# A change to a kernel

A Trainium2 kernel in Tile for eight cores. Each change is traced through the code before it is run; then its result is given, and at the end why.

## The inputs

From the reference program:

~~~python
kernel_name = 'mk_conv_seq_d1_conv_nchw512_abba49'
_drawn_inputs = setup_float32
def setup_float32(seed: int = 0):
    np.random.seed(seed)
    _w = jnp.asarray
    def _rec_inputs():
        import jax
        import jax.numpy as jnp
        _gk = jax.random.key(0)
        x = 7.22e-05 + 1 * jax.random.normal(jax.random.fold_in(_gk, 1), (16, 512, 32, 32), jnp.float32)
        return x
    x = _rec_inputs()
    def _L0_conv_setup():
        import jax, jax.numpy as jnp
        import numpy as np
        import math
        B, C, H, W = (16, 512, 32, 32)
        GROUPS = 32
        EPS = 1e-05
        def group_norm(x, w, b):
            Bx, Cx, Hx, Wx = x.shape
            xg = x.reshape(Bx, GROUPS, Cx // GROUPS, Hx, Wx)
            mean = xg.mean(axis=(2, 3, 4), keepdims=True)
            var = xg.var(axis=(2, 3, 4), keepdims=True)
            xg = (xg - mean) * jax.lax.rsqrt(var + EPS)
            xn = xg.reshape(Bx, Cx, Hx, Wx)
            return xn * w[None, :, None, None] + b[None, :, None, None]
        key = jax.random.key(0)
        ks = jax.random.split(key, 4)
        x = jax.random.normal(ks[0], (B, C, H, W), dtype=jnp.float32)
        gn_w = jnp.ones((C,), dtype=jnp.float32)
        gn_b = jnp.zeros((C,), dtype=jnp.float32)
        qkv_w = jax.random.normal(ks[1], (3 * C, C), dtype=jnp.float32) * (1.0 / math.sqrt(C))
        qkv_b = jnp.zeros((3 * C,), dtype=jnp.float32)
        out_w = jax.random.normal(ks[2], (C, C), dtype=jnp.float32) * (1.0 / math.sqrt(C))
        out_b = jnp.zeros((C,), dtype=jnp.float32)
        return {'x': x, 'gn_w': gn_w, 'gn_b': gn_b, 'qkv_w': qkv_w, 'qkv_b': qkv_b, 'out_w': out_w, 'out_b': out_b}
    _L0_conv_all = _L0_conv_setup()
    _L0_conv_in = {k: v for k, v in _L0_conv_all.items() if k in ('gn_w', 'gn_b', 'qkv_w', 'qkv_b', 'out_w', 'out_b', )}
    del _L0_conv_all
    return {
        "x": x,
        "L0_conv_gn_w": _L0_conv_in["gn_w"],
        "L0_conv_gn_b": _L0_conv_in["gn_b"],
        "L0_conv_qkv_w": _L0_conv_in["qkv_w"],
        "L0_conv_qkv_b": _L0_conv_in["qkv_b"],
        "L0_conv_out_w": _L0_conv_in["out_w"],
        "L0_conv_out_b": _L0_conv_in["out_b"],
    }
def setup_float32(seed=0):
    import zlib
    import numpy as np
    out = dict(_drawn_inputs(seed))
    spreads = {'L0_conv_gn_w': (1.0, 0.6),
     'L0_conv_gn_b': (0.0, 0.1),
     'L0_conv_qkv_b': (0.0, 0.1),
     'L0_conv_out_b': (0.0, 0.1)}
    factors = {}
    for name, (base, spread) in spreads.items():
        noise = np.random.default_rng([zlib.crc32(name.encode()), seed]).standard_normal(out[name].shape)
        drawn = base * np.exp(spread * noise) if base else spread * noise
        out[name] = jnp.asarray(drawn.astype(out[name].dtype))
    for name, factor in factors.items():
        out[name] = (out[name] * factor).astype(out[name].dtype)
    return out
def setup_inputs():
    return {k: jnp.asarray(v).astype(jnp.bfloat16) for k, v in setup_float32(0).items()}
~~~

## The kernel

This version passes the check below.

~~~python
import math
import concourse.bass as bass
import concourse.tile as tile
from concourse import mybir
from concourse.libnrt import get_dma_mask_from_physical, logical_to_physical_core_id
BF = mybir.dt.bfloat16
F32 = mybir.dt.float32
I32 = mybir.dt.int32
ACT = mybir.ActivationFunctionType
ALU = mybir.AluOpType
AX = mybir.AxisListType
ET = mybir.EngineType
P = 128
C = 512
N = 1024
KT = 4
NT = 8
EPS = 1e-5
SCALE = 1.0 / math.sqrt(512.0)
SUM_LO = 1e-18
SUM_HI = 1e18
SEGS = [[(0, 512), (512, 512)], [(0, 512), (512, 256), (768, 256)]]
def input_shard_spec():
    axes = ("core_a", "core_b", "hbm")
    return {"x": (axes, None, None, None), "L0_conv_out_w": (axes, None)}
def kernel(tc, ins, outs):
    nc = tc.nc
    x, gn_w, gn_b = ins["x"], ins["L0_conv_gn_w"], ins["L0_conv_gn_b"]
    qkv_w, qkv_b = ins["L0_conv_qkv_w"], ins["L0_conv_qkv_b"]
    out_w, out_b = ins["L0_conv_out_w"], ins["L0_conv_out_b"]
    out = outs[0]
    groups = [list(range(8))]
    out_v = out[:, :, :, :].rearrange("(r t) c h w -> t r c (h w)", t=2)
    mm = nc.tensor.matmul
    rounds = [(0, ct, 0, N) for ct in range(KT)]
    rounds += [(1, ct, n0, nl) for n0, nl in SEGS[1] for ct in range(KT)]
    NR = len(rounds)
    with (
        tc.sbuf_pool(name="const", bufs=1) as cp,
        tc.sbuf_pool(name="work", bufs=1) as wp,
        tc.sbuf_pool(name="tmp", bufs=3) as tp,
        tc.sbuf_pool(name="small", bufs=4) as sp,
        tc.psum_pool(name="pS", bufs=3) as ps_s,
        tc.psum_pool(name="pA", bufs=3) as ps_acc,
        tc.psum_pool(name="pX", bufs=2) as ps_safe,
        tc.tile_pool(name="dram", bufs=1, space=bass.MemoryType.DRAM) as dp,
    ):
        land_d = dp.tile([4, 8, P, N], BF, name="land_d", addr_space="Local")
        land_s = cp.tile([P, KT, 7, N], BF, name="land_s")
        wall = cp.tile([P, 8, 258], BF, name="wall")
        def land(r, rank):
            b, ct, n0, nl = rounds[r]
            return land_d[ct, rank] if b == 0 else land_s[:, ct, rank - 1, n0 : n0 + nl]
        def acc():
            return ps_acc.tile([P, 512], F32, name="acc")
        def sps():
            return ps_s.tile([P, 512], F32, name="S")
        def aux():
            return ps_safe.tile([P, 512], F32, name="X")
        wqk = wp.tile([P, 4, 2, C], BF, name="hw", bufs=2)
        wq, wk = (wqk[:, 2 * q : 2 * q + 2].rearrange("p a b c -> p (a b) c") for q in range(2))
        wv = wp.tile([P, KT, C], BF, name="wv")
        wor = cp.tile([64, C], BF, name="wor")
        xs = [cp.tile([P, KT, N], BF, name=f"x{b}") for b in range(2)]
        x_d = [x[b].rearrange("(k p) h w -> p k (h w)", p=P) for b in range(2)]
        vg = cp.tile([8, P], BF, name="vg")
        vb = cp.tile([16, P], BF, name="vb")
        with tc.manual_schedule(engines={ET.SP, ET.Activation, ET.Pool}):
            nc.gpsimd.dma_start(vg[0:4, :], gn_w[:].rearrange("(k p) -> k p", p=P))
            nc.gpsimd.dma_start(vg[4:8, :], gn_b[:].rearrange("(k p) -> k p", p=P))
            nc.gpsimd.dma_start(vb[0:12, :], qkv_b[:].rearrange("(k p) -> k p", p=P))
            nc.gpsimd.dma_start(vb[12:16, :], out_b[:].rearrange("(k p) -> k p", p=P))
            def load_w(k):
                nc.sync.dma_start(wq[:, k, :], qkv_w[k * P : (k + 1) * P, :])
                nc.sync.dma_start(wk[:, k, :], qkv_w[C + k * P : C + (k + 1) * P, :])
            nc.sync.dma_start(xs[0][:, 0, :], x_d[0][:, 0, :])
            nc.scalar.dma_start(xs[0][:, 1, :], x_d[0][:, 1, :])
            nc.sync.dma_start(xs[0][:, 2, :], x_d[0][:, 2, :])
            load_w(0)
            nc.sync.dma_start(xs[0][:, 3, :], x_d[0][:, 3, :])
            nc.sync.dma_start(wor[:], out_w[:, :])
            for k in range(1, KT):
                load_w(k)
            for k2 in range(2):
                nc.sync.dma_start(xs[1][:, 2 * k2 : 2 * k2 + 2, :], x_d[1][:, 2 * k2 : 2 * k2 + 2, :])
            nc.sync.dma_start(wv[:], qkv_w[2 * C : 3 * C, :].rearrange("(k p) c -> p k c", p=P))
        warm = cp.tile([P, 512], BF, name="warm")
        nc.vector.memset(warm[:], 0.0)
        epst = cp.tile([P, 1], F32, name="epst")
        nc.vector.memset(epst[:], EPS)
        mhalf = cp.tile([P, KT], F32, name="mhalf")
        nc.vector.memset(mhalf[:], -0.5)
        ident = cp.tile([P, P], BF, name="ident")
        nc.gpsimd.memset(ident[:], 0.0)
        nc.gpsimd.affine_select(
            out=ident[:], in_=ident[:], compare_op=ALU.not_equal, fill=1.0,
            base=0, pattern=[[-1, P]], channel_multiplier=1,
        )
        ones = cp.tile([P, P], BF, name="ones")
        nc.gpsimd.memset(ones[:], 1.0)
        gavg = cp.tile([P, P], F32, name="gavg")
        nc.gpsimd.memset(gavg[:], 1.0 / 16.0)
        g3 = gavg[:].rearrange("p (g j) -> p g j", j=16)
        nc.gpsimd.affine_select(
            out=g3, in_=g3, compare_op=ALU.is_ge, fill=0.0,
            base=0, pattern=[[-16, 8], [0, 16]], channel_multiplier=1,
        )
        nc.gpsimd.affine_select(
            out=g3, in_=g3, compare_op=ALU.is_ge, fill=0.0,
            base=15, pattern=[[16, 8], [0, 16]], channel_multiplier=-1,
        )
        hs = [cp.tile([P, KT, N], BF, name=f"h{b}") for b in range(2)]
        msb = cp.tile([P, KT, C], BF, name="msb")
        kb = cp.tile([P, KT], F32, name="kb")
        vt = cp.tile([P, 8], F32, name="vt")
        vbt = cp.tile([P, 16], F32, name="vbt")
        bqv = cp.tile([P, 16], BF, name="bqv")
        wot = cp.tile([P, KT, 2, 64], BF, name="wot")
        wps = cp.tile([P, 258], BF, name="wps")
        ob = cp.tile([P, KT], F32, name="ob")
        def warm_pe(n):
            pw = acc()
            for _ in range(n):
                mm(pw[:], warm[:, 0:P], warm[:], start=True, stop=True)
        def load_gn_vecs():
            pv = aux()
            mm(pv[:, 0:8], vg[:], ident[0:8, 0:8], start=True, stop=True)
            nc.scalar.copy(vt[:], pv[:, 0:8])
        def transpose_wo():
            pt = aux()
            mm(pt[:, 256:272], vb[:], ident[0:16, 0:16], start=True, stop=True)
            for i in range(KT):
                mm(pt[:, i * 64 : (i + 1) * 64], wor[:, i * P : (i + 1) * P], ident[0:64, 0:64], start=True, stop=True)
            nc.scalar.copy(bqv[:], pt[:, 256:272])
            nc.scalar.copy(vbt[:], pt[:, 256:272])
            for q in range(2):
                nc.scalar.copy(wot[:, :, q, :], pt[:, 0:256].rearrange("p (i c) -> p i c", i=KT))
        def gn_stats(b, on_act=(), shared=()):
            sq = sp.tile([P, KT + 1, 2], F32, name="sq")
            def act_sums(col, k, lo, hi):
                for s, f, scale in ((0, ACT.Identity, 1.0 / N), (1, ACT.Square, 1.0 / math.sqrt(N))):
                    junk = sp.tile([P, N], BF, name="ab", bufs=1)
                    nc.scalar.activation(junk[:, lo:hi], xs[b][:, k, lo:hi], f, scale=scale, accum_out=sq[:, col, s : s + 1])
            for k in range(KT):
                if k in on_act:
                    act_sums(k, k, 0, N)
                    continue
                if k in shared:
                    act_sums(KT, k, 512, N)
                n = 1 if k in shared else 2
                st = sp.tile([P, 2, 6], F32, name="bst")
                for i in range(n):
                    nc.vector.bn_stats(st[:, i, :], xs[b][:, k, i * 512 : (i + 1) * 512])
                nc.vector.bn_aggr(sq[:, k, :], st[:, 0:n, :].rearrange("p a s -> p (a s)"))
                nc.vector.scalar_tensor_tensor(sq[:, k, 1:2], sq[:, k, 0:1], sq[:, k, 0:1], sq[:, k, 1:2], ALU.mult, ALU.add)
                if k in shared:
                    nc.vector.scalar_tensor_tensor(sq[:, k, :], sq[:, k, :], 0.5, sq[:, KT, :], ALU.mult, ALU.add)
            return sq
        def gn_groups(sq):
            pg = aux()
            mm(pg[:, 0:8], gavg[:], sq[:, 0:KT, :].rearrange("p k s -> p (k s)"), start=True, stop=True)
            return pg[:, 0:8].rearrange("p (k s) -> p s k", s=2)
        def gn_factors(g, on_act):
            v = sp.tile([P, 6, KT], F32, name="gnv")
            nc.vector.tensor_copy(v[:, 0, :], g[:, 0, :])
            nc.vector.tensor_tensor(v[:, 1, :], v[:, 0, :], v[:, 0, :], ALU.mult)
            nc.vector.tensor_tensor(v[:, 2, :], g[:, 1, :], v[:, 1, :], ALU.subtract)
            nc.vector.tensor_scalar(v[:, 2, :], v[:, 2, :], 0.0, EPS, ALU.max, ALU.add)
            if on_act:
                nc.scalar.activation(v[:, 1, :], v[:, 2, :], ACT.Sqrt)
            else:
                nc.gpsimd.tensor_tensor(v[:, 3, :], v[:, 2, :], mhalf[:], ALU.pow)
            nc.vector.tensor_tensor(v[:, 0, :], v[:, 0, :], vt[:, 0:4], ALU.mult)
            if on_act:
                nc.vector.reciprocal(v[:, 3, :], v[:, 1, :])
            nc.vector.tensor_tensor(v[:, 5, :], v[:, 0, :], v[:, 3, :], ALU.mult)
            nc.vector.tensor_tensor(v[:, 4, :], v[:, 3, :], vt[:, 0:4], ALU.mult)
            nc.vector.tensor_tensor(v[:, 5, :], v[:, 5, :], vt[:, 4:8], ALU.subtract)
            return v
        def gn_apply(b, v, k, lo, hi):
            nc.vector.tensor_scalar(hs[b][:, k, lo:hi], xs[b][:, k, lo:hi], v[:, 4, k : k + 1], v[:, 5, k : k + 1], ALU.mult, ALU.subtract)
        def prep_m(pms, kjs):
            for k, j in kjs:
                mm(pms[j][:], wq[:, k, j * P : (j + 1) * P], wk[:, k, :], start=k == 0, stop=k == KT - 1)
        def evac_m(pms):
            for j in range(KT):
                nc.scalar.copy(msb[:, j, :], pms[j][:])
        def prep_kb():
            pk = aux()
            for j in range(KT):
                for k in range(KT):
                    mm(pk[:, j : j + 1], wk[:, k, j * P : (j + 1) * P], bqv[:, k : k + 1], start=k == 0, stop=k == KT - 1)
            nc.scalar.copy(kb[:], pk[:, 0:KT])
        def prep_out_slice():
            pm = aux()
            for j in range(KT):
                for k in range(KT):
                    mm(pm[:, j * 64 : (j + 1) * 64], wv[:, k, j * P : (j + 1) * P], wot[:, k, 0, :], start=k == 0, stop=k == KT - 1)
            for k in range(KT):
                mm(pm[:, 256:257], wot[:, k, :, :].rearrange("p q c -> p (q c)"), bqv[:, 8 + k : 9 + k], start=k == 0, stop=k == KT - 1)
            nc.scalar.copy(wps[:, 0:257], pm[:, 0:257])
            c32 = sp.tile([P, 1], F32, name="c32")
            nc.scalar.copy(c32[:], pm[:, 256:257])
            nc.scalar.activation(wps[:, 257:258], wps[:, 256:257], ACT.Identity, bias=c32[:], scale=-1.0)
        def gather_out(cc):
            cc.remote_dma_broadcast_einops(wall[:], wps[:], remote_sem=cc.sems[NR], repeat="R p f -> S p R f")
            cc.wait_inc(cc.sems[NR], 16, acquire=[wall[:]])
        def out_bias():
            for q in range(2):
                part = slice(q * 64, q * 64 + 64)
                hi, lo = (wall[part, :, c].rearrange("p (k q) -> p k q", q=2)[:, :, q] for c in (256, 257))
                nc.vector.tensor_tensor(ob[part, :], lo, vbt[part, 12:16], ALU.add)
                nc.vector.tensor_tensor(ob[part, :], ob[part, :], hi, ALU.add)
        t_t = [wp.tile([P, KT, N], BF, name="t", bufs=2) for b in range(2)]
        v_t = [wp.tile([P, KT, 2 * C], BF, name="v") for b in range(2)]
        at_t = [[wp.tile([P, NT, 512], BF, name=f"at{hf}") for hf in range(2)] for b in range(2)]
        rr_t = [[wp.tile([P, 512], F32, name=f"rr{hf}") for hf in range(2)] for b in range(2)]
        def at_ap(b, n0, nl, i):
            hf, o = divmod(n0, 512)
            return at_t[b][hf][:, i, o : o + nl]
        def rr_ap(b, n0, nl):
            hf, o = divmod(n0, 512)
            return rr_t[b][hf][:, o : o + nl]
        def t_proj(b, hf, pts, hook=None):
            order = [(k, j) for k in range(KT) for j in range(KT)] if b == 0 and hf == 0 else [(k, j) for j in range(KT) for k in range(KT)]
            for k, j in order:
                mm(pts[j][:], msb[:, k, j * P : (j + 1) * P], hs[b][:, k, hf * 512 : (hf + 1) * 512], start=k == 0, stop=k == KT - 1)
                if hook is not None:
                    hook(k, j)
            for j in range(KT):
                nc.scalar.activation(t_t[b][:, j, hf * 512 : (hf + 1) * 512], pts[j][:], ACT.Identity, bias=kb[:, j : j + 1])
        hw_t = [wp.tile([P, 4, 2, 512], BF, name="hw", bufs=2) for b in range(2)]
        ww = wp.tile([P, 4, 4, P], BF, name="wv")
        def left_sums(b):
            h, s = hs[b], hw_t[b]
            sub = ALU.subtract
            nc.gpsimd.tensor_tensor(s[:, 0], h[:, 0:2, 512:N], h[:, 2:4, 512:N], ALU.add)
            nc.gpsimd.tensor_tensor(s[:, 1], s[:, 0], h[:, 0:2, 0:512], sub)
            nc.gpsimd.tensor_tensor(s[:, 2], h[:, 0:2, 0:512], h[:, 0:2, 512:N], sub)
            nc.gpsimd.tensor_tensor(s[:, 3], h[:, 2:4, 0:512], s[:, 1], sub)
        def right_sums(tt, d, b11, b12, b21, b22):
            sub = ALU.subtract
            tt(d[:, 0], b12, b11, sub)
            tt(d[:, 1], b22, d[:, 0], sub)
            tt(d[:, 2], b22, b12, sub)
            tt(d[:, 3], b21, d[:, 1], sub)
        def right_sums_w():
            right_sums(nc.gpsimd.tensor_tensor, ww, wall[:, 0:4, 0:P], wall[:, 4:8, 0:P], wall[:, 0:4, P:256], wall[:, 4:8, P:256])
        def v_proj(b, i):
            h, s = hs[b], hw_t[b]
            lo, hi = slice(i * P, (i + 1) * P), slice(512 + i * P, 512 + (i + 1) * P)
            ae, fg, bb, cd = sps(), acc(), acc(), sps()
            def prod(dst, l, r):
                for k in range(2):
                    mm(dst, l(k), r(k), start=k == 0, stop=k == 1)
            def w(half, k0):
                return lambda k: wall[:, half * 4 : half * 4 + 4, (k0 + k) * 64 : (k0 + k + 1) * 64]
            def t(q):
                return lambda k: ww[:, q, :, k * 64 : (k + 1) * 64]
            def left(q):
                return lambda k: s[:, q, k, lo]
            prod(ae[:, 0:256], lambda k: h[:, k, lo], w(0, 0))
            prod(ae[:, 256:512], left(0), t(0))
            c = tp.tile([P, 512], F32, name="ae", bufs=2)
            nc.scalar.copy(c[:], ae[:])
            prod(fg[:, 0:256], left(1), t(1))
            prod(fg[:, 256:512], left(2), t(2))
            prod(bb[:, 0:256], lambda k: h[:, 2 + k, lo], w(0, 2))
            prod(cd[:, 0:256], left(3), w(1, 2))
            prod(cd[:, 256:512], lambda k: h[:, 2 + k, hi], t(3))
            def combine(before=None):
                u2 = tp.tile([P, 256], F32, name="u2", bufs=2)
                u = tp.tile([P, 512], F32, name="tm")
                v, add = v_t[b], ALU.add
                nc.vector.tensor_tensor(u2[:], fg[:, 0:256], c[:, 0:256], add)
                nc.gpsimd.tensor_tensor(u[:, 0:256], u2[:], c[:, 256:512], add)
                if before is not None:
                    before()
                nc.vector.tensor_tensor(v[:, i, 0:256], bb[:, 0:256], c[:, 0:256], add)
                nc.vector.tensor_tensor(u[:, 256:512], fg[:, 256:512], u2[:], add)
                nc.gpsimd.tensor_tensor(v[:, i, 768:1024], u[:, 256:512], c[:, 256:512], add)
                return lambda: nc.vector.tensor_tensor(v[:, i, 256:768], cd[:], u[:], add)
            return combine
        class Scores:
            def __init__(self, b, n0, nl, short=False):
                self.seg, self.short = (b, n0, nl), short
                self.parts = []
            def tiles(self, lo, hi, hook=None):
                b, n0, nl = self.seg
                sums = self.parts
                for i in range(lo, hi):
                    pS = sps()
                    for k in range(KT):
                        mm(pS[:, 0:nl], hs[b][:, k, i * P : (i + 1) * P], t_t[b][:, k, n0 : n0 + nl], start=k == 0, stop=k == KT - 1)
                    nc.scalar.activation(at_ap(b, n0, nl, i), pS[:, 0:nl], ACT.Exp, scale=SCALE)
                    if i % 2 and not (self.short and i == NT - 1):
                        s = tp.tile([P, 512], BF, name="s1")
                        nc.vector.tensor_tensor(s[:, 0:nl], at_ap(b, n0, nl, i - 1), at_ap(b, n0, nl, i), ALU.add)
                        sums.append(s)
                    if i % 4 == 3 and not (self.short and i == NT - 1):
                        s = tp.tile([P, 512], BF, name="s2")
                        nc.vector.tensor_tensor(s[:, 0:nl], sums[-2][:, 0:nl], sums[-1][:, 0:nl], ALU.add)
                        sums[-2:] = [s]
                    if hook is not None:
                        hook(i)
            def sums(self):
                b, n0, nl = self.seg
                if self.short:
                    return self.parts + [at_ap(b, n0, nl, NT - 2), at_ap(b, n0, nl, NT - 1)]
                s = tp.tile([P, 512], BF, name="s3", bufs=2)
                nc.vector.tensor_tensor(s[:, 0:nl], self.parts[0][:, 0:nl], self.parts[1][:, 0:nl], ALU.add)
                return [s]
        def scores(b, n0, nl, hook=None, short=False):
            sc = Scores(b, n0, nl, short)
            sc.tiles(0, NT, hook)
            return sc.sums()
        class RowSums:
            def __init__(self, segs):
                self.segs = segs
                self.nb = sum(nl for _, nl in segs) // P
                self.bad = sp.tile([P, 8], BF, name="bad")
                self.at = 0
                self.dg = None
                self.spread_done = []
            def add_parts(self, pf, parts, lo, hi, nj):
                for j in range(nj):
                    for i in range(lo, hi):
                        mm(pf[:, j : j + 1], parts[i][:, j * P : (j + 1) * P], ones[:, 0:1], start=i + j == 0, stop=i == len(parts) - 1 and j == nj - 1)
            def sums(self, b, n0, nl, parts, recip=False, pf=None, done=0):
                nj = nl // P
                pf = aux() if pf is None else pf
                self.add_parts(pf, parts, done, len(parts), nj)
                if recip:
                    self.r = sp.tile([P, 4], F32, name="r")
                    nc.vector.reciprocal(self.r[:, 0:nj], pf[:, 0:nj])
                c = sp.tile([P, 4], F32, name="c")
                nc.vector.tensor_scalar(c[:, 0:nj], pf[:, 0:nj], SUM_HI, SUM_LO, ALU.min, ALU.max)
                nc.vector.tensor_tensor(self.bad[:, self.at : self.at + nj], c[:, 0:nj], pf[:, 0:nj], ALU.not_equal)
                self.at += nj
                self.cur = (b, n0, nl)
            def direct(self, s):
                b, n0, nl = self.cur
                pr = aux()
                mm(pr[:, 0:nl], ones[:], s[:, 0:nl], start=True, stop=True)
                nc.vector.reciprocal(rr_ap(b, n0, nl), pr[:, 0:nl])
                self.spread_done.append((n0, nl))
            def through_dram(self):
                b, n0, nl = self.cur
                rd = dp.tile([1, 512], F32, name=f"rd{b}_{n0}", addr_space="Local")
                nc.sync.dma_start(out=rd[0, :].rearrange("(j p) -> p j", p=P), in_=self.r[:])
                nc.sync.dma_start(out=rr_ap(b, n0, nl), in_=rd[0, :].partition_broadcast(P))
                self.spread_done.append((n0, nl))
            def inverse(self, between=()):
                b, n0, nl = self.cur
                nj = nl // P
                self.dg = tp.tile([P, 2, 256], BF, name="dgr", bufs=2)
                r = self.r
                hi = sp.tile([P, 4], BF, name="rhi")
                nc.vector.tensor_copy(hi[:, 0:nj], r[:, 0:nj])
                lo = sp.tile([P, 4], F32, name="rlo")
                nc.vector.tensor_tensor(lo[:, 0:nj], r[:, 0:nj], hi[:, 0:nj], ALU.subtract)
                for step in between:
                    step()
                for q, v in enumerate((r, lo)):
                    for j in range(nj):
                        nc.scalar.mul(self.dg[:, q, j * P : (j + 1) * P], ident[:], v[:, j : j + 1])
            def set_one(self, b, s=None):
                if s is not None:
                    nc.vector.memset(s[:], 1.0 / P)
                for n0, nl in self.spread_done:
                    nc.vector.memset(rr_ap(b, n0, nl), 1.0)
                if self.dg is not None:
                    nl = self.cur[2]
                    for j in range(nl // P):
                        nc.vector.tensor_copy(self.dg[:, 0, j * P : (j + 1) * P], ident[:])
                    nc.vector.memset(self.dg[:, 1, 0:nl], 0.0)
            def spread(self):
                b, n0, nl = self.cur
                self.spread_done.append((n0, nl))
                pr = aux()
                for q in range(2):
                    mm(pr[:, 0:nl], ones[:], self.dg[:, q, 0:nl], start=q == 0, stop=q == 1)
                nc.scalar.copy(rr_ap(b, n0, nl), pr[:, 0:nl])
                self.dg = None
            def count(self):
                pc = aux()
                mm(pc[0:1, 0 : self.nb], ones[:, 0:1], self.bad[:, 0 : self.nb], start=True, stop=True)
                fi = sp.tile([1, 1], I32, name="fi")
                with nc.allow_low_precision("a count of at most 1024"):
                    nc.vector.tensor_reduce(fi[:], pc[0:1, 0 : self.nb], axis=AX.X, op=ALU.add)
                self.fi = fi
        def safe_softmax(b, n0, nl):
            for m0 in range(n0, n0 + nl, P):
                hf, o = divmod(m0, 512)
                at = at_t[b][hf]
                pS = [ps_safe.tile([P, 512], F32, name="X") for _ in range(2)]
                mx = sp.tile([P, 8], F32, name="mx")
                for mh in range(2):
                    for k in range(KT):
                        mm(pS[mh][:], t_t[b][:, k, m0 : m0 + P], hs[b][:, k, mh * 512 : (mh + 1) * 512], start=k == 0, stop=k == KT - 1)
                    nc.vector.reduce_max(mx[:, mh : mh + 1], pS[mh][:], axis=AX.X)
                nc.vector.tensor_tensor(mx[:, 2:3], mx[:, 0:1], mx[:, 1:2], ALU.max)
                nc.vector.tensor_scalar(mx[:, 3:4], mx[:, 2:3], -SCALE, None, ALU.mult)
                ab = sp.tile([P, N], BF, name="ab", bufs=1)
                for mh in range(2):
                    nc.scalar.activation(ab[:, mh * 512 : (mh + 1) * 512], pS[mh][:], ACT.Exp, bias=mx[:, 3:4], scale=SCALE, accum_out=mx[:, 4 + mh : 5 + mh])
                nc.vector.tensor_tensor(mx[:, 6:7], mx[:, 4:5], mx[:, 5:6], ALU.add)
                nc.vector.reciprocal(mx[:, 7:8], mx[:, 6:7])
                dg = sp.tile([P, P], BF, name="dg", bufs=1)
                nc.vector.tensor_scalar(dg[:], ident[:], mx[:, 7:8], None, ALU.mult)
                for q in range(2):
                    pt = ps_safe.tile([P, 512], F32, name="X")
                    for j in range(4):
                        mb = q * 4 + j
                        mm(pt[:, j * P : (j + 1) * P], ab[:, mb * P : (mb + 1) * P], dg[:], start=True, stop=True)
                    nc.vector.tensor_copy(at[:, q * 4 : (q + 1) * 4, o : o + P], pt[:].rearrange("p (j n) -> p j n", j=4))
        def guarded(b, g, redo=(), s=None):
            rv = nc.values_load(
                g.fi[:], engines=[ET.PE, ET.Activation, ET.DVE], min_val=0, max_val=1 << 20,
                skip_runtime_bounds_check_because="only compared with zero",
            )
            with tc.If(rv > 0):
                for n0, nl in g.segs:
                    safe_softmax(b, n0, nl)
                g.set_one(b, s)
                for ct, po in redo:
                    av_mm(b, ct, *g.segs[0], po)
        def n_arrive(r):
            root = logical_to_physical_core_id(0)
            return sum(
                bin(get_dma_mask_from_physical(logical_to_physical_core_id(s), root)).count("1")
                for s in range(1, 8)
            )
        def flush(cc, r):
            b, ct, n0, nl = rounds[r]
            src = land_d[ct, 1:8] if b == 0 else land_s[:, ct, :, n0 : n0 + nl]
            cc.wait_inc(cc.sems[r], n_arrive(r), acquire=[src])
            dst = out_v[b, 1:8, ct * P : (ct + 1) * P, n0 : n0 + nl]
            if b == 1:
                dst = dst.rearrange("r c n -> c r n")
            nc.sync.dma_start(dst, src)
        sent = []
        def send(cc, os, local=None):
            rs = [len(sent) + i for i in range(len(os))]
            sent.extend(rs)
            for arm in tc.SwitchCoreId([ET.Pool, ET.SP], n=128):
                rank = arm.logical % 8
                root = logical_to_physical_core_id(arm.logical - rank)
                if rank == 0:
                    cc.wait_entry_barrier(synchronizes=[land_d[0]])
                    for r, o in zip(rs, os):
                        b, ct, n0, nl = rounds[r]
                        nc.gpsimd.dma_start(out_v[b, 0, ct * P : (ct + 1) * P, n0 : n0 + nl], o[:])
                        flush(cc, r)
                    continue
                mask = get_dma_mask_from_physical(arm.pa.phys, root)
                for r, o in zip(rs, os):
                    cc.remote_dma(
                        land(r, rank), o[:], remote_sem=cc.sems[r],
                        pid=root % 8, routing_id=arm.pa.rid,
                        dma_engine_mask=mask, local_sem=local,
                    )
                if local is not None:
                    cc.wait_inc(
                        local, len(os) * bin(mask).count("1"),
                        acquire_for_writing=[o[:] for o in os], block_collective=True,
                    )
        def av_mm(b, ct, n0, nl, po=None, hooks=None):
            po = acc() if po is None else po
            for i, k in enumerate((0, 4, 1, 5, 2, 6, 3, 7)):
                mm(po[:, 0:nl], v_t[b][:, k % 4, k // 4 * C + ct * P : k // 4 * C + (ct + 1) * P], at_ap(b, n0, nl, k), start=i == 0, stop=i == NT - 1)
                if hooks and i in hooks:
                    hooks[i]()
            return po
        def av_scale(b, n0, nl, po):
            tm = tp.tile([P, 512], F32, name="tm")
            nc.vector.tensor_tensor(tm[:, 0:nl], po[:, 0:nl], rr_ap(b, n0, nl), ALU.mult)
            return tm
        def av_add(b, ct, n0, nl, tm, o_ap):
            nc.vector.scalar_tensor_tensor(o_ap, tm[:, 0:nl], ob[:, ct : ct + 1], xs[b][:, ct, n0 : n0 + nl], ALU.add, ALU.add)
        def av_out(b, ct, n0, nl, po, o_ap):
            av_add(b, ct, n0, nl, av_scale(b, n0, nl, po), o_ap)
        with (
            tc.collective(replica_groups=groups, shared_outs=[land_d[:], land_s[:], wall[:]], sems=NR + 2) as cc,
            tc.manual_schedule(engines={ET.PE, ET.Activation, ET.DVE}),
        ):
            dummy = sp.tile([P, 2], F32, name="dummy")
            nc.scalar.activation(dummy[:, 0:1], epst[:], ACT.Sqrt)
            warm_pe(12)
            sq = gn_stats(0, on_act=(1,), shared=(3,))
            pms = [sps(), sps(), sps(), acc()]
            kjs = [(k, j) for k in range(KT) for j in range(KT)]
            prep_m(pms, kjs[0:4])
            load_gn_vecs()
            transpose_wo()
            prep_m(pms, kjs[4:7])
            v = gn_factors(gn_groups(sq), True)
            prep_m(pms, kjs[7:])
            for lo in (0, 512):
                for k in range(KT):
                    gn_apply(0, v, k, lo, lo + 512)
            evac_m(pms)
            nc.scalar.activation(dummy[:, 1:2], epst[:], ACT.Exp)
            def hook_t(k, j):
                if (k, j) == (2, 3):
                    prep_kb()
            t_proj(0, 0, [acc(), acc(), sps(), sps()], hook_t)
            prep_out_slice()
            gather_out(cc)
            t_proj(0, 1, [sps(), acc(), acc(), acc()])
            sq = gn_stats(1)
            v = gn_factors(gn_groups(sq), False)
            for k in range(KT):
                gn_apply(1, v, k, 0, N)
            left_sums(0)
            right_sums_w()
            left_sums(1)
            (a0, a1), (b0, b1, b2) = SEGS
            g0 = RowSums(SEGS[0])
            s_a0 = scores(0, *a0)
            def hook_a(i):
                if i == 1:
                    g0.sums(0, *a0, s_a0, True)
                    g0.through_dram()
            s_a1 = Scores(0, *a1)
            s_a1.tiles(0, NT, hook_a)
            last = None
            for i in range(KT):
                if i == 1:
                    s_a1 = s_a1.sums()
                last = v_proj(0, i)(last)
                if i == 1:
                    g0.sums(0, *a1, s_a1, True)
                if i == 2:
                    g0.count()
                    g0.through_dram()
            last()
            out_bias()
            t_proj(1, 0, [acc(), acc(), acc(), sps()])
            guarded(0, g0)
            t_proj(1, 1, [acc(), acc(), acc(), sps()])
            for ct in range(KT):
                o = cp.tile([P, N], BF, name=f"o0_{ct}")
                for n0, nl in SEGS[0]:
                    av_out(0, ct, n0, nl, av_mm(0, ct, n0, nl), o[:, n0 : n0 + nl])
                send(cc, [o])
            def out1(seg, ct, po):
                n0, nl = seg
                o = cp.tile([P, nl], BF, name=f"o1_{n0}_{ct}")
                av_out(1, ct, n0, nl, po, o[:])
                send(cc, [o])
            g1, g2, g3 = (RowSums([seg]) for seg in SEGS[1])
            s_b0 = Scores(1, *b0)
            s_b0.tiles(0, NT)
            last = None
            for i in range(KT):
                if i == 1:
                    s_b0 = s_b0.sums()
                combine = v_proj(1, i)
                if i == 3:
                    guarded(1, g1, s=s_b0[0])
                last = combine(last)
                if i == 1:
                    g1.sums(1, *b0, s_b0)
                if i == 2:
                    g1.count()
            last()
            g1.direct(s_b0[0])
            for ct in range(3):
                out1(b0, ct, av_mm(1, ct, *b0))
            s_b1 = scores(1, *b1, short=True)
            po = av_mm(1, 3, *b0, hooks={2: lambda: g2.sums(1, *b1, s_b1, True), 4: g2.count})
            g2.inverse()
            guarded(1, g2)
            out1(b0, 3, po)
            out1(b1, 0, av_mm(1, 0, *b1, hooks={5: g2.spread}))
            out1(b1, 1, av_mm(1, 1, *b1))
            sc = Scores(1, *b2, short=True)
            sc.tiles(0, 6)
            out1(b1, 2, av_mm(1, 2, *b1))
            sc.tiles(6, NT)
            st = {}
            def first_parts():
                st["pf"] = aux()
                g3.add_parts(st["pf"], sc.sums(), 0, 3, b2[1] // P)
            po3 = av_mm(1, 3, *b1, hooks={
                1: first_parts,
                3: lambda: g3.sums(1, *b2, sc.sums(), True, st["pf"], 3),
            })
            o3 = cp.tile([P, b1[1]], BF, name="o1_512_3")
            def scale3():
                st["tm"] = av_scale(1, *b1, po3)
            g3.inverse((scale3,))
            po0 = av_mm(1, 0, *b2, hooks={1: g3.count, 6: g3.spread})
            av_add(1, 3, *b1, st["tm"], o3[:])
            send(cc, [o3])
            guarded(1, g3, redo=((0, po0),))
            os = []
            for ct in range(KT):
                po = av_mm(1, ct, *b2) if ct else po0
                os.append(cp.tile([P, b2[1]], BF, name=f"o1_{b2[0]}_{ct}"))
                av_out(1, ct, *b2, po, os[ct][:])
            send(cc, os, cc.sems[NR + 1])
~~~

## The check

Each version is built for the chip and then run in the instruction-level simulator with its race detector on. The run must end, and the outputs must be finite and agree with the reference within bounds. A version can fail by a data race, a semaphore race, a deadlock, NaN or inf, wrong values, a read of memory that it has not written, or a refusal by the build. The simulator fills memory that was never written with NaN and refuses most reads of bytes that still belong to an earlier tile. Tile gives a tile its slot at its first write; tiles of one tag take their slots in the order in which the code first writes them, while other ready work may be reordered; a deadlock over slots is found when the kernel is built. The race detector takes semaphore waits and drains, with what follows from them, as order. Queue order serves between TensorE's matmuls and transposes, except in the row-tile case below; on another engine it does not order a compute instruction's write after an earlier compute instruction's read, whatever the distance. It also counts as data races, when nothing orders them, two engines on one PSUM bank and 32-partition quadrant, reads included; two matmuls from different row tiles of one tiling mode into one bank and quadrant; and two Pool instructions in which different Q7 cores both read or both write the same 16 partitions, the cores being counted from each operand's start partition. A wait on an engine's compute instruction covers its earlier compute instructions. Most reads of SBUF or PSUM bytes last written under another tensor's name are refused, padding included.

## Change 1, to the kernel above

~~~diff
--- before.py
+++ after.py
@@ -240,12 +240,49 @@
             nc.gpsimd.tensor_tensor(s[:, 3], h[:, 2:4, 0:512], s[:, 1], sub)
         def right_sums(tt, d, b11, b12, b21, b22):
             sub = ALU.subtract
-            tt(d[:, 0], b12, b11, sub)
-            tt(d[:, 1], b22, d[:, 0], sub)
-            tt(d[:, 2], b22, b12, sub)
-            tt(d[:, 3], b21, d[:, 1], sub)
+            tt(d[0], b12, b11, sub)
+            tt(d[1], b22, d[0], sub)
+            tt(d[2], b22, b12, sub)
+            tt(d[3], b21, d[1], sub)
         def right_sums_w():
-            right_sums(nc.gpsimd.tensor_tensor, ww, wall[:, 0:4, 0:P], wall[:, 4:8, 0:P], wall[:, 0:4, P:256], wall[:, 4:8, P:256])
+            right_sums(nc.vector.tensor_tensor, [ww[:, q] for q in range(4)], wall[:, 0:4, 0:P], wall[:, 4:8, 0:P], wall[:, 0:4, P:256], wall[:, 4:8, P:256])
+        um = [wp.tile([P, 2, 2, 256], BF, name="o0", bufs=4) for _ in range(2)]
+        kbd = cp.tile([P, 2], F32, name="kbd")
+        def right_sums_m():
+            blocks = [msb[:, k : k + 2, j : j + 256] for k in (0, 2) for j in (0, 256)]
+            right_sums(nc.vector.tensor_tensor, [um[q // 2][:, q % 2] for q in range(4)], *blocks)
+            nc.vector.tensor_tensor(kbd[:], kb[:, 2:4], kb[:, 0:2], ALU.subtract)
+        def t_products(b, jj):
+            h, s, t = hs[b], hw_t[b], t_t[b]
+            (a, e, c), (f, g, bb, d) = [sps() for _ in range(3)], [acc() for _ in range(4)]
+            lo, hi = slice(0, 512), slice(512, N)
+            def prod(dst, w, r):
+                for k in range(2):
+                    mm(dst[:], w[:, k, jj * P : (jj + 1) * P], r[:, k, :], start=k == 0, stop=k == 1)
+            def u(q):
+                return um[q // 2][:, q % 2]
+            prod(a, msb[:, 0:2, 0:256], h[:, 0:2, lo])
+            prod(e, u(0), s[:, 0])
+            asb = tp.tile([P, 512], F32, name="ae", bufs=2)
+            esb = tp.tile([P, 512], F32, name="ae", bufs=2)
+            nc.scalar.activation(asb[:], a[:], ACT.Identity, bias=kb[:, jj : jj + 1])
+            nc.scalar.activation(esb[:], e[:], ACT.Identity, bias=kbd[:, jj : jj + 1])
+            prod(f, u(1), s[:, 1])
+            prod(g, u(2), s[:, 2])
+            prod(bb, msb[:, 2:4, 0:256], h[:, 2:4, lo])
+            prod(c, msb[:, 2:4, 256:512], s[:, 3])
+            prod(d, u(3), h[:, 2:4, hi])
+            def combine():
+                add = ALU.add
+                u2, u3, u4 = (tp.tile([P, 512], F32, name="tm") for _ in range(3))
+                nc.vector.tensor_tensor(u2[:], f[:], asb[:], add)
+                nc.gpsimd.tensor_tensor(u4[:], u2[:], esb[:], add)
+                nc.vector.tensor_tensor(u3[:], g[:], u2[:], add)
+                nc.vector.tensor_tensor(t[:, jj, lo], bb[:], asb[:], add)
+                nc.gpsimd.tensor_tensor(t[:, 2 + jj, hi], u3[:], esb[:], add)
+                nc.vector.tensor_tensor(t[:, jj, hi], d[:], u3[:], add)
+                nc.vector.tensor_tensor(t[:, 2 + jj, lo], c[:], u4[:], add)
+            return combine
         def v_proj(b, i):
             h, s = hs[b], hw_t[b]
             lo, hi = slice(i * P, (i + 1) * P), slice(512 + i * P, 512 + (i + 1) * P)
@@ -513,8 +550,9 @@
             for k in range(KT):
                 gn_apply(1, v, k, 0, N)
             left_sums(0)
+            left_sums(1)
+            right_sums_m()
             right_sums_w()
-            left_sums(1)
             (a0, a1), (b0, b1, b2) = SEGS
             g0 = RowSums(SEGS[0])
             s_a0 = scores(0, *a0)
@@ -536,11 +574,12 @@
                     g0.through_dram()
             last()
             out_bias()
-            t_proj(1, 0, [acc(), acc(), acc(), sps()])
+            combine = t_products(1, 0)
             guarded(0, g0)
-            t_proj(1, 1, [acc(), acc(), acc(), sps()])
+            combine()
+            t_products(1, 1)()
             for ct in range(KT):
-                o = cp.tile([P, N], BF, name=f"o0_{ct}")
+                o = wp.tile([P, N], BF, name="o0", bufs=4)
                 for n0, nl in SEGS[0]:
                     av_out(0, ct, n0, nl, av_mm(0, ct, n0, nl), o[:, n0 : n0 + nl])
                 send(cc, [o])
~~~

### Trace

1. The hunks in diff order.
- `right_sums` now indexes a list `d[q]`. `right_sums_w` moves from Pool to DVE and passes four slices of `ww`.
- New SBUF tiles: `um`, two tiles of tag `o0` in `wp` (bufs=4, 2048 B each), and `kbd`, [P,2] F32.
- New `right_sums_m` reads `msb` and `kb`, and writes `um` and `kbd` on DVE.
- New `t_products` uses seven PSUM products: `a, e, c` from `sps()`, `f, g, bb, d` from `acc()`. It also uses tags `ae` and `tm`, and writes `t_t[1]`.
- `left_sums(1)` moves ahead of the right sums, and `right_sums_m()` is added.
- `t_proj(1, 0)` and `t_proj(1, 1)` give way to `t_products(1, 0)`, `guarded(0, g0)`, `combine()`, then `t_products(1, 1)()`.
- The `o` tiles of batch 0 move from four `cp` names to `wp` tag `o0`, bufs=4.

2. `right_sums_w`. The list holds `ww[:, q]`, each [P,4,128], and each `wall` block is [P,4,128]. The values are unchanged. On DVE both SBUF inputs start at partition 0, so the different-quadrant hazard that the Trainium skill gives under "VectorE: DVE Perf Modes" has no first instruction here. `ww` takes the `wv` slot after `prep_out_slice` has read the weights, and that code precedes it. Could DVE block for ever on `wall`? The gather's source `wps` comes from ACT copies and PE products issued earlier, none of which follows these DVE sums. No cycle.

3. The algebra. Let B11=`msb[:,0:2,0:256]`, B12=`msb[:,0:2,256:512]`, B21=`msb[:,2:4,0:256]`, B22=`msb[:,2:4,256:512]`. The comprehension yields them in exactly the order of the parameters.
- u(0)=B12-B11, u(1)=B22-u(0), u(2)=B22-B12, u(3)=B21-u(1).
- The left sums are s0=H12+H22, s1=s0-H11, s2=H11-H12, s3=H21-s1.
- The products a=B11·H11, e=u0·s0, f=u1·s1, g=u2·s2, bb=B21·H21, c=B22·s3, d=u3·H22 are the seven Winograd products.
- u2=f+a, u3=u2+g, u4=u2+e. The outputs are bb+a at `t[jj, lo]`, u4+c at `t[2+jj, lo]`, u3+d at `t[jj, hi]`, and u3+e at `t[2+jj, hi]`. All four fit the block positions.

4. Biases. `asb` carries kb[jj], and `esb` carries kb[2+jj]-kb[jj]. The two outputs containing `e` get kb[2+jj], and the other two get kb[jj]. For jj=0 the blocks are 0 and 2; for jj=1 they are 1 and 3. Every block of `t_t[1]` is written in both halves before the scores of batch 1. Bf16 rounding of `um` adds some error to the logits, of the kind `ww` already carries; no gross error follows.

5. Operand legality. Each DVE sum in `combine` has one PSUM input and one SBUF input. The Pool sums read `u2, esb` and `u3, esb`, all in SBUF. Each product is [P,512] F32, 2048 B, one bank. Legal.

6. SBUF tags. In `combine` the first writes are u2, u4, u3: three `tm` tiles against bufs=3. `ae` has two slots, with `asb` then `esb`; the pair for jj=1 waits for the reads by the first combine, which comes earlier. `hw_t[1]` takes a slot of `hw` once `wqk` is finished, and `prep_kb` and `prep_m` come earlier. These close.

7. Tag `o0`. The first writes are um[0], um[1], then four `o` tiles: six tiles over four slots. The last reads of `um` are the PE products of `t_products(1, 1)`, ahead of `av_mm(0, 0, ...)` in PE order, so um's slots are free before the first `o` is written. Four `o` tiles then have four slots. Could a later `o` instead take the slot of a sent `o` whose remote DMA has no `local_sem`? Which free slot is picked is not in the printed lines, so this stays open and unproved.

8. PSUM tag `S` in `t_products(1, 0)`. bufs=3. First-write order is a, e, c. `a` and `e` are read by ACT activations placed straight after them, and `c` is the third tile. With `cd` of the last v_proj released by `last()` before, there is room.

9. PSUM tag `acc`, bufs=3. First writes in code order:
- `prod(f, u(1), s[:, 1])` takes slot one.
- `prod(g, u(2), s[:, 2])` takes slot two.
- `prod(bb, ...)` takes slot three.
- `prod(d, u(3), h[:, 2:4, hi])` is a fourth live tile.

Is one of f, g, bb released before `d`? Their only readers are inside `combine`: `u2` reads f, `u3` reads g, and the `t[:, jj, lo]` sum reads bb. No ACT copy empties any of them. The write of `d` therefore needs at least `nc.vector.tensor_tensor(u2[:], f[:], asb[:], add)` to have been placed.

10. Where is that sum placed? For jj=0 the order is `combine = t_products(1, 0)`, then `guarded(0, g0)`, then `combine()`. PE, Activation and DVE are under `manual_schedule`, so each keeps code order. `guarded` loads a value on all three engines and opens `tc.If(rv > 0)`, a block scheduled as one discrete unit.
- On PE, the first `d` matmul precedes the If.
- On DVE, the If precedes `u2`, the first reader of `f`.
- `d` needs the slot that `u2` and its companions release.

So d waits for a combine sum, the sum waits for the If, and the If waits for d. That is a cycle over slots.

11. Could an earlier tile free a fourth slot? `ps_acc` has exactly three, and earlier acc tiles (`fg` and `bb` of v_proj 3) are released by `last()` ahead of this point, which gives the three and no more. Could the scheduler hoist `u2` over the If? The manual order of DVE forbids it, and instructions outside do not interleave with the block. Could `d` slip behind the If? PE's manual order forbids that too.

12. Contrast within the code. v_proj holds two acc and two S tiles across `guarded(1, g1, ...)`, and both fit. `t_products(1, 1)()` has the same four acc tiles, but its combine follows with no If, so its `d` would simply wait for DVE. Only the jj=0 call is caught.

13. Weighing. The acc cycle lies in the build's slot allocation and depends on no timing, so it is met before any run. The open question on `o0` would be later and is only possible. The forecast is a deadlock found at build, at the first write of `d` in `t_products(1, 0)`.

Verdict before the run: it deadlocks (chance of passing: 4 in 100).

### Result

The version deadlocked.

~~~text
concourse.bass_interp.DeadlockException: Deadlock detected!
Tile acc_722 (needed by I-739, InstMatmult from kernel.py::261) is waiting for a slot of tag 'acc' (without tag= or offset=, a tile's tag is its name) of pool 'pA' (bufs=3); all of that tag's slots are held by acc_719, acc_720, acc_721.
If the tiles on a line above must be live at the same time, raise bufs= for their tag or give some of them another tag.
Core 0, ins I-740, InstMatmult from kernel.py::261 deadlocked waiting for instruction I-739, InstMatmult from kernel.py::261 to start in instruction I-740
Core 0, ins I-743, InstTensorLoad from kernel.py::455 deadlocked waiting for instruction I-740, InstMatmult from kernel.py::261 to start in instruction I-743
Core 0, ins I-746, BassTileConditionalBlock from kernel.py::459 deadlocked waiting for instruction I-743, InstTensorLoad from kernel.py::455 to start in instruction I-746
Core 0, ins I-1024, InstTensorTensor from kernel.py::278 deadlocked waiting for instruction I-746, BassTileConditionalBlock from kernel.py::459 to start in instruction I-1024
Core 0, ins I-1025, InstTensorTensor from kernel.py::279 deadlocked waiting for instruction I-1024, InstTensorTensor from kernel.py::278 to complete in instruction I-1025
Core 0, ins I-1026, InstTensorTensor from kernel.py::280 deadlocked waiting for instruction I-1024, InstTensorTensor from kernel.py::278 to complete in instruction I-1026
Core 0, ins I-1026, InstTensorTensor from kernel.py::280 deadlocked waiting for instruction I-1025, InstTensorTensor from kernel.py::279 to start in instruction I-1026
Core 0, ins I-1027, InstTensorTensor from kernel.py::281 deadlocked waiting for instruction I-1026, InstTensorTensor from kernel.py::280 to start in instruction I-1027
Core 0, ins I-1028, InstTensorTensor from kernel.py::282 deadlocked waiting for instruction I-1026, InstTensorTensor from kernel.py::280 to complete in instruction I-1028
Core 0, ins I-1029, InstTensorTensor from kernels/tile_own_547c16
~~~

## Trying a fix

Steps 9 and 10 found this. `acc_722` is `d`, held out by `acc_719` to `acc_721` (`f`, `g`, `bb`); I-740, load I-743 and block I-746 stand before I-1024, the first sum of `combine`. An S slot, which ACT frees before the If, must carry `d`.

~~~diff
--- before.py
+++ after.py
@@ -255,5 +255,5 @@
         def t_products(b, jj):
             h, s, t = hs[b], hw_t[b], t_t[b]
-            (a, e, c), (f, g, bb, d) = [sps() for _ in range(3)], [acc() for _ in range(4)]
+            (a, e, c, d), (f, g, bb) = [sps() for _ in range(4)], [acc() for _ in range(3)]
             lo, hi = slice(0, 512), slice(512, N)
             def prod(dst, w, r):
~~~

Tag `S` is now first written as a, e, c, d. The ACT reads of `a` and `e` precede the If, so `d` gets a slot; across the If only c, d and three acc tiles stay live, and the safe path uses tag `X`. PSUM keeps eight banks. The nearly full SBUF is left as it was by the patch. Chance of passing: 77 in 100.

The patched version passed the check.

The run confirms that `d` in tag `S` closes the build deadlock and that nothing else fails the check; the patched version was not run on a chip. The patch cures the fault: every product is kept, and the combine stays behind the If. "An S slot [...] must carry `d`" is too strong: calling `combine()` before `guarded(0, g0)` would also free an `acc` slot, at the cost of that placement.

## Why change 1 failed

The rule is in the message, a tile waits until a slot of its tag is free, together with `tc.manual_schedule(engines={ET.PE, ET.Activation, ET.DVE})`, which keeps code order on those engines. The old `t_proj` calls were safe: three `acc` tiles and one `S` tile each, emptied by ACT before returning, so no PSUM tile was held across `guarded(0, g0)`.

On a chip. The build stops while the instructions are being ordered, so no program exists and nothing reaches a chip.

The trace in hindsight. The cause was reached, chiefly in steps 9 and 10. One detail is false. Step 11 says that `fg` and `bb` of v_proj 3 are released by `last()`: their readers are the sums in `combine`, which `last = v_proj(0, i)(last)` runs before that, while `last()` reads only `cd` and `u`. The three `acc` slots are free all the same. The count in step 12 holds: across `guarded(1, g1, ...)` the `acc` tiles are `fg` and `bb`, and the `S` tiles are `cd` of i=3 and `cd` of i=2, whose reader `last` runs only inside `combine(last)`; `ae` has been copied by ACT.

The doubt left open in step 7, whether a later `o` reuses the slot of a sent one, could not be settled by a failure that stops the build. The patched version keeps tag `o0` with bufs=4, six tiles over four slots, and passes. Step 7 named an allocation choice that is not printed and did not rest the verdict on it.

To carry over. When products are split into a compute part and a later combine, count for each tag the tiles that are live at once, those still held from earlier code included. If a write needs a slot beyond bufs, and fixed engine order places a conditional block that both engines enter after that write on one engine and, on another, before a reader that each tile holding a slot still awaits, the build deadlocks. A surplus tile alone, as in `t_products(1, 1)()`, makes no such cycle.
